# A change to a kernel

A Trainium2 kernel in raw Bass. Each change is traced through the code before it is run; then its result is given, and at the end why.

## The inputs

From the reference program:

~~~python
kernel_name = 'mk_gnn_resnorm_d4_gnn_r64_c579d6'
~~~

The reference program's inputs, by name, type and shape:

~~~text
x: float32 [100000, 64]
src: int32 [25000]
dst: int32 [25000]
edge_attr_2: float32 [25000, 2]
L0_gnn_proj_cosim: float32 [64, 64]
L0_gnn_W_ffn: float32 [64, 64]
L0_gnn_b_ffn: float32 [64]
L1_gnn_W_fc: float32 [64, 64]
L1_gnn_W_attn: float32 [1, 386]
L1_gnn_W_edge: float32 [2, 2]
L1_gnn_W_e2n: float32 [64, 2]
L1_gnn_W_m1: float32 [64, 64]
L1_gnn_W_m2: float32 [64, 64]
L2_gnn_W: float32 [64, 256]
L2_gnn_att_src: float32 [1, 4, 64]
L2_gnn_att_dst: float32 [1, 4, 64]
L2_gnn_bias: float32 [64]
L3_gnn_W1: float32 [128, 64]
L3_gnn_b1: float32 [64]
L3_gnn_W2: float32 [64, 64]
L3_gnn_b2: float32 [64]
~~~

## The kernel

This version passes the check below. Parts that the changes do not touch are left out, as marked.

~~~python
import numpy as np
from contextlib import ExitStack
from functools import partial
import concourse.bass as bass
from concourse import mybir
N, D, E = 100000, 64, 25000
SE = 1024
NS = (E + SE - 1) // SE
EP = NS * SE
LASTC = E - (NS - 1) * SE
HW = 512
NG = N // SE
RC = EP // 128
HEADS = 4
EPS = 1e-5
# ... lines 16 to 20 left out
A = mybir.AluOpType
ACT = mybir.ActivationFunctionType
AX = mybir.AxisListType.X
# ... lines 24 to 28 left out
def merge(*streams):
    at = [[next(g), i, g] for i, g in enumerate(streams)]
# ... lines 31 to 44 left out
def together(*parts):
    return lambda T, s, par, k: merge(*(part(T, s, par, k) for part in parts))
def pipelined(eng, S, *stages, unrolled=False):
    def slot(first, i):
        going = []
        for d, stage in reversed(list(enumerate(stages))):
            s = first - d
            if s >= 0 and (i is not None or s < NS):
                at_s, turn = (s, 0) if i is None else (2 * i + s, i)
                if stage is not None:
                    going.append(stage(of(S, s % 2), at_s, s % 2, turn + (s // 2 + 1)))
        side_by_side(*going)
    lead = len(stages) // 2 * 2
    turns = 0 if unrolled else (NS - lead) // 2
    for t in range(lead):
        slot(t, None)
    if not unrolled:
        with eng.Fori(0, turns) as i:
            slot(lead, i)
            slot(lead + 1, i)
    for t in range(lead + 2 * turns, NS + len(stages) - 1):
        slot(t, None)
def paced(eng, S, nodes, owns, unrolled=False):
    def slot(first, i):
        going = []
        for d, stage in reversed(list(enumerate(nodes))):
            n = first - d
            if n >= 0 and stage is not None:
                at_n, turn = (n, 0) if i is None else (4 * i + n, 2 * i)
                if not isinstance(at_n, int) or at_n < 2 * NS:
                    going.append(stage(of(S, n % 2), at_n, n % 2, turn + (n // 2 + 1)))
        going = [g for g in going if g]
        for d, stage in owns:
            s = (first - d) // 2
            if (first - d) % 2 == 0 and s >= 0 and (i is not None or s < NS):
                at_s, turn = (s, 0) if i is None else (2 * i + s, i)
                going.append(stage(of(S, "_own%d" % (s % 2)), at_s, s % 2, turn + (s // 2 + 1)))
        side_by_side(*going)
    lead, turns = 8, 0 if unrolled else 9
    for t in range(lead):
        slot(t, None)
    if not unrolled:
        with eng.Fori(0, turns) as i:
            for t in range(4):
                slot(lead + t, i)
    for t in range(lead + 4 * turns, 2 * NS + 6):
        slot(t, None)
# ... lines 92 to 95 left out
def per_row(t):
    return t.rearrange("p (j o) -> p j o", o=1).to_broadcast([128, 8, D])
def rows(t):
    return t.rearrange("p (j f) -> p j f", f=D)
def build(nc, a, out):
    ctx = ExitStack()
    with ctx:
# ... lines 103 to 116 left out
        table = [dram(f"table{k}", [2 * EP, D]) for k in range(4)]
# ... lines 118 to 121 left out
        XD = sb("XD", [128, NS * HW])
        XS = sb("XS", [128, NS * HW])
        SAME = sb("SAME", [128, NS * HW], U8)
        MORE = sb("MORE", [128, NS * HW], U8)
# ... lines 126 to 132 left out
        GB = sb("GB", [128, 2, HW])
# ... lines 134 to 142 left out
        W = [[work[:, (par * NW + i) * HW:(par * NW + i + 1) * HW] for i in range(NW)] for par in range(2)]
        wk = W[0]
        XN = sb("XN", [128, 2, HW])
# ... lines 146 to 152 left out
        center = sb("center", [128, 128])
# ... lines 154 to 158 left out
        chain = sb("chain", [128, 128])
# ... lines 160 to 170 left out
        P = [ctx.enter_context(nc.psum_tensor(f"P{i}", [128, HW], F32)) for i in range(8)]
        BN = [[P[4 * par][:, :], P[4 * par + 2][:, :], P[4 * par + 3][:, :]] for par in range(2)]
        bff, relub, bias2, b1, b2, eps_t, eps_2 = (vec[:, i:i + 1] for i in (0, 1, 2, 4, 5, 6, 7))
# ... lines 174 to 178 left out
        bias_row = sb("bias_row", [128, D])
        inv_scale, about, shift = (vec[:, i:i + 1] for i in (8, 9, 11))
# ... lines 181 to 202 left out
        S, SA = Sems("su_"), Sems("a_")
# ... lines 204 to 210 left out
        before, grow, rest = XS[:, 0:RC].bitcast(I32), XS[:, 256:256 + RC], XS[:, 512:512 + RC]
        with nc.Block() as block:
# ... lines 213 to 215 left out
            def _(sp):
# ... lines 217 to 246 left out
                sp.dma_start(table[0][EP:2 * EP, :].rearrange("(s p j) f -> p s (j f)", p=128, j=8),
                             XN[:, 0:1, :].to_broadcast([128, NS, HW])).then_inc(S("init"), 16)
                sp.wait_ge(S("init"), 16)
            @block.gpsimd
            def _(pool):
                pool.iota(row_i[:, :].rearrange("p (s j) -> p s j", j=8), [[SE, NS], [1, 8]], base=0,
                          channel_multiplier=8).then_inc(S("iota"), 1)
                pool.memset(XN[:, 0, :], 0.0).then_inc(S("fill"), 1)
# ... lines 255 to 258 left out
            def _(dve):
                step = [0]
                def link(ins):
                    step[0] += 1
                    ins.then_inc(S("dve"), 1)
                    dve.wait_ge(S("dve"), step[0])
# ... lines 265 to 307 left out
                for side in range(2):
                    link(dve.tensor_tensor(Pr, Wsb, Att[:, side * 256:(side + 1) * 256], A.mult))
                    link(dve.tensor_reduce(sml[:, side * 4:side * 4 + 4], Pr.rearrange("p (h d) -> p h d", h=HEADS), AX, A.add))
                link(dve.tensor_tensor(sml[:, 8:12], sml[:, 0:4], sml[:, 4:8], A.add))
                for h in range(2):
                    lo, hi = h * 64, h * 64 + 64
                    cols = lambda base: two_l[lo:hi, base + h:base + h + 7:2]
# ... lines 315 to 331 left out
                link(dve.tensor_copy(chain[:, :], P[4][:, 0:128]))
                link(dve.tensor_reduce(red[:, 0:1], bias_row[:, :], AX, A.add))
                link(dve.tensor_scalar(red[:, 1:2], red[:, 0:1], 1.0 / D, None, A.mult))
                link(dve.tensor_scalar(bias_row[:, :], bias_row[:, :], red[:, 1:2], None, A.subtract))
            @block.tensor
            def _(pe):
                pe.wait_ge(S("folded"), 1)
                pe.matmul(P[0][:, 0:128], center[:, :], IW, start=True, stop=True)
# ... lines 340 to 349 left out
                pe.matmul(P[4][:, 0:128], wk[0][:, 0:128], center[:, :], start=True, stop=True).then_inc(S("pe"), 1)
            @block.scalar
            def _(act):
                act.wait_ge(S("blocks_zero"), 1)
                for lo in (0, 64):
                    for t, name in blocks:
                        act.dma_start(t[lo:lo + 64, lo:lo + 64], a[name]).then_inc(S("block_load"), 16)
                    for k in range(HEADS):
                        act.dma_start(wh[k][lo:lo + 64, lo:lo + 64], a["w2l"][:, k * D:(k + 1) * D]).then_inc(S("block_load"), 16)
# ... lines 359 to 361 left out
        def at(t, s):
            return t[:, bass.ds(s * HW, HW)]
        def rows_of(t, first):
            return t[bass.ds(first, SE), :].rearrange("(p j) f -> p (j f)", p=128)
        def gather_rounds(pool, S, look, table_k):
            for s in range(NS):
                par = s % 2
                pool.wait_ge(S(f"slot_free{par}"), s // 2 + 1)
                for j in filled(s):
                    pool.indirect_dma_start(GA[:, par, j * D:(j + 1) * D], None, table_k,
                                            bass.IndirectOffsetOnAxis(ap=look[:, s * 8 + j:s * 8 + j + 1], axis=0)
                                            ).then_inc(S(f"gathered{par}"), 16)
        def transpose4(pe, dst, src):
            for q in range(4):
                ins = pe.transpose(dst[:, q * 128:(q + 1) * 128], src[:, q * 128:(q + 1) * 128], ident[:, :])
            return ins
# ... lines 378 to 388 left out
        def norm_pe(pe, T, s, par, k, far=False):
            yield 0
            pe.wait_ge(T("u"), k)
            for q in range(4):
                ins = pe.matmul(norm_bank(par, far)[:, q * 128:(q + 1) * 128], W[par][4][:, q * 128:(q + 1) * 128], center[:, :],
                                start=True, stop=True)
            ins.then_inc(T("centred"), 1)
        def back_pe(pe, T, s, par, k):
            yield 0
# ... lines 398 to 403 stand in the diff
        def norm_act(act, T, s, par, k, far=False):
            yield 1
            act.wait_ge(T("centred"), k)
            act.activation(W[par][5], norm_bank(par, far)[:, :], ACT.Square).then_inc(T("square"), 1)
            yield 3
            act.wait_ge(T("variance"), k)
            act.activation(small[:, par, 8:16], small[:, par, 0:8], ACT.Sqrt, scale=1.0 / D, bias=eps_t).then_inc(T("deviation"), 1)
        def norm_dve(dve, T, s, par, k, free="stored", count=None, far=False):
            yield 2
            dve.wait_ge(T("square"), k)
            dve.tensor_reduce(small[:, par, 0:8], rows(W[par][5]), AX, A.add).then_inc(T("variance"), 1)
            yield 4
            dve.wait_ge(T("deviation"), k)
            dve.reciprocal(small[:, par, 16:24], small[:, par, 8:16]).then_inc(T("rstd"), 1)
            dve.wait_ge(T("rstd"), k)
            count = 16 * k if count is None else count
# ... lines 420 to 429 stand in the diff
            sp.dma_start(rows_of(table_k, s * SE), W[par][6]).then_inc(T("stored"), 16)
        def storing(sp, S):
            for par in range(2):
                sp.sem_inc(S(f"stored{par}"), 16)
        def all_stored(sp, S):
            sp.wait_ge(S("stored0"), 16 * (NS // 2 + 2))
            sp.wait_ge(S("stored1"), 16 * (NS // 2 + 1))
        BACK = [W[0][5], W[1][5]]
        def pass_back(dve, S, run=None):
            dve.memset(car[:, :], 0.0).then_inc(S("car0"), 1)
            dve.wait_ge(S("car0"), 1)
            for par in range(2):
                dve.sem_inc(S(f"back_free{par}"), 1)
            def body(s, par, k, n):
                dve.wait_ge(S(f"back_free{par}"), k)
                settle(dve, S("settled"))
                B = BACK[par]
                for h in (1, 0):
                    lo, hi = 64 * h, 64 * h + 64
                    other = slice(64 - lo, 128 - lo)
                    x, more = (at(t, (NS - 1) - s)[lo:hi, :] for t in (XD, MORE))
                    dve.tensor_tensor_scan(B[lo:hi, ::-1], more, x, car[lo:hi, :], A.mult, A.add).then_inc(S(f"back{h}"), 1)
                    dve.wait_ge(S(f"back{h}"), n)
                    dve.tensor_copy(car[other, :], B[lo:hi, 0:1]).then_inc(S(f"back_carry{h}"), 1)
                    dve.wait_ge(S(f"back_carry{h}"), n)
            if run is None:
                supers(dve, body)
            else:
                def stage(T, s, par, k):
                    yield 0
                    body(s, par, k, 2 * k - 1 + par)
                run(stage)
            dve.wait_ge(S("back_free0"), NS // 2 + 2)
            dve.wait_ge(S("back_free1"), NS // 2 + 1)
        def keep_back(act, S, s, par, n):
            act.wait_ge(S("back_carry0"), n)
            act.activation(at(XD, (NS - 1) - s), BACK[par], ACT.Copy).then_inc(S(f"back_free{par}"), 1)
        def zero_carry(dve, S, value=0.0):
            dve.memset(car[:, :], value).then_inc(S("carry_start"), 1)
            dve.wait_ge(S("carry_start"), 1)
        def sm(par, k, n=1):
            return SMALL[par][:, k * 8:(k + n) * 8]
        def root(act, T, par, dst, src, name):
            act.activation(sm(par, dst), sm(par, src), ACT.Sqrt, scale=1.0 / D, bias=eps_t).then_inc(T(name), 1)
        def double_root(act, T, par, dst, src, name):
            act.activation(sm(par, dst), sm(par, src), ACT.Sqrt, scale=(1.0 + EPS) / D, bias=eps_2).then_inc(T(name), 1)
        def dense_pe(pe, T, par, k, b):
            VT = W[par][0]
            yield b
            pe.wait_ge(T("vt"), k)
            if not (isinstance(k, int) and k == 1):
                pe.wait_ge(T("y0"), k - 1)
            for w, p in ((center, BN[par][1]), (chain, BN[par][2])):
                for q in range(4):
                    ins = pe.matmul(p[:, q * 128:(q + 1) * 128], VT[:, q * 128:(q + 1) * 128], w[:, :], start=True, stop=True)
                ins.then_inc(T("dense_mm"), 1)
        def dense_square(act, T, par, k, b):
            yield b
            act.wait_ge(T("dense_mm"), 2 * k)
            act.activation(W[par][1], BN[par][1], ACT.Square).then_inc(T("sq1"), 1)
        def dense_sum(dve, T, par, k, b):
            yield b
            dve.wait_ge(T("sq1"), k)
            dve.tensor_reduce(sm(par, 0), rows(W[par][1]), AX, A.add).then_inc(T("ss1"), 1)
        def biased(dve, T, par, k):
            Y = W[par][2]
            dve.tensor_tensor(rows(Y), rows(BN[par][2]), per_row(sm(par, 2)), A.mult).then_inc(T("y0"), 1)
            dve.wait_ge(T("y0"), k)
            dve.tensor_tensor(rows(Y), rows(Y), bias_row[:, :].rearrange("p (o f) -> p o f", o=1).to_broadcast([128, 8, D]),
                              A.add).then_inc(T("y"), 1)
        def node_load(sp, T, par, k, first):
            yield 0
            sp.wait_ge(T("xn_free"), k)
            sp.dma_start(XNS[par], rows_of(a["x"], first)).then_inc(T("xn"), 16)
        def node_store(sp, T, par, k, first):
            yield 2
            sp.wait_ge(T("out_ready"), k)
            sp.dma_start(rows_of(out, first), W[par][3]).then_inc(T("out_stored"), 16)
        def node_pe0(pe, T, n, par, k):
# ... lines 509 to 512 left out
            pe.sem_inc(T("xn_free"), 1)
        def node_pe1(pe, T, n, par, k):
            yield from dense_pe(pe, T, par, k, 0)
        def node_act0(act, T, n, par, k):
            yield 4
            act.wait_ge(T("xt"), k)
            act.activation(W[par][0], BN[par][0], ACT.Identity, bias=relub).then_inc(T("vt"), 1)
        def node_act1(act, T, n, par, k):
            yield from dense_square(act, T, par, k, 3)
        def node_act2(act, T, n, par, k):
# ... lines 523 to 525 left out
        def node_act3(act, T, n, par, k):
            yield 0
            act.wait_ge(T("y"), k)
            act.activation(W[par][4], W[par][2], ACT.Square).then_inc(T("sq2"), 1)
# ... lines 530 to 532 left out
        def node_dve2(dve, T, n, par, k):
# ... lines 534 to 536 left out
            dve.reciprocal(sm(par, 2), sm(par, 2)).then_inc(T("r1"), 1)
            dve.wait_ge(T("r1"), k)
            biased(dve, T, par, k)
        def node_dve3(dve, T, n, par, k):
            yield 1
            dve.wait_ge(T("sq2"), k)
            dve.tensor_reduce(sm(par, 4), rows(W[par][4]), AX, A.add).then_inc(T("ss2"), 1)
            yield 3
            dve.wait_ge(T("sd2"), k)
            dve.reciprocal(sm(par, 5), sm(par, 5)).then_inc(T("r2"), 1)
            dve.wait_ge(T("r2"), k)
            dve.wait_ge(T("out_stored"), 16 * k)
            dve.tensor_tensor(rows(W[par][3]), rows(W[par][2]), per_row(sm(par, 5)), A.mult).then_inc(T("out_ready"), 1)
        NODES = 2 * NS
        def is_node(n, base):
            return not isinstance(n, int) or base + n <= NG
        def is_last(n, base):
# ... lines 554 to 564 stand in the diff
                if is_last(n, base):
                    yield 2
                    sp.wait_ge(S(f"out_stored{1 - par}"), 16 * ((n + 1) // 2 + 1))
# ... lines 568 to 585 stand in the diff
            LO, XO = (g[:, :, :].rearrange("p a c -> p (a c)")[:, 0:K * RC].rearrange("p (h c) -> p h c", h=K) for g in (GA, GB))
            half = [work[:, 4096 + i * 512:4096 + i * 512 + K * RC // 2].bitcast(BF16) for i in range(PARTS)]
            rest = work[:, 4096 + 6 * 512:4096 + 6 * 512 + K * RC]
            all_ = lambda m: m[:, :].rearrange("p (o c) -> p o c", o=1).to_broadcast([128, K, RC])
            by_head = lambda rows_: rows_.rearrange("h (p c) -> p h c", p=128)
            N_PARTS = 2 + own
            @block.sync
            def _(sp):
                for t, lo in ((L, 0), (T, K), (LO, 2 * K))[:N_PARTS]:
                    sp.dma_start(t, by_head(logits[lo:lo + K, :])).then_inc(S("load"), 16)
                for part in range(PARTS):
                    sp.wait_ge(S("weights"), part + 1)
                    sp.dma_start(by_head(weights[part * K:(part + 1) * K, :]),
                                 half[part].rearrange("p (h c) -> p h c", h=K)).then_inc(S("store"), 16)
                sp.wait_ge(S("store"), 16 * PARTS)
            up_in, down_in = carry[0:K, 0:129], carry[0:K, 256:385]
            @block.vector
            def _(dve):
                step = [0]
                def link(ins):
                    step[0] += 1
                    ins.then_inc(S("dve"), 1)
                    dve.wait_ge(S("dve"), step[0])
                def whole_runs():
                    for i, mask in enumerate((row_neg, row_low, row_same, row_more)):
                        link(dve.tensor_reduce(red[:, i:i + 1], mask[:, :], AX, A.min))
                        link(dve.tensor_copy(runs[:, i * HEADS:(i + 1) * HEADS], red[:, i:i + 1].to_broadcast([128, HEADS])))
                def scans(src, up, down, up_mask, down_mask, op0, op1, start, r):
                    def every(begin_up, begin_down):
                        for h in range(K):
                            dve.tensor_tensor_scan(up[:, h, :], up_mask[:, :], src[:, h, :], begin_up(h), op0, op1)
                        for h in range(K):
                            ins = dve.tensor_tensor_scan(down[:, h, ::-1], down_mask[:, ::-1], src[:, h, ::-1], begin_down(h), op0, op1)
                        link(ins)
# ... lines 620 to 639 left out
                dve.wait_ge(S("load"), 16 * N_PARTS)
# ... lines 641 to 663 left out
                link(dve.reciprocal(R, R))
# ... lines 665 to 679 left out
            def _(pe):
                if not own:
                    pe.wait_ge(S("runs"), 1)
                    for i in range(4):
                        ins = pe.transpose(P[2][0:HEADS, 128 * i:128 * i + 128], runs[:, HEADS * i:HEADS * (i + 1)], ident[:, :])
                    ins.then_inc(S("run_rows"), 1)
                for r in range(2):
                    pe.wait_ge(S("ends"), r + 1)
                    for i in range(2):
                        ins = pe.transpose(P[0][0:K, 128 * i:128 * i + 128], ends[:, HEADS * i:HEADS * i + K], ident[:, :])
                    ins.then_inc(S("ends_row"), 1)
# ... lines 691 to 693 left out
        with nc.Block() as block:
# ... lines 695 to 703 left out
            def _(pe):
                def edge(T, s, par, k):
# ... lines 706 to 711 left out
                    transpose4(pe, ends_bank(par, 1), GB[:, par, :]).then_inc(T("ends_fm"), 1)
# ... lines 713 to 717 left out
                    pe.sem_inc(T("slot_free"), 1)
# ... lines 719 to 722 left out
                def lookup(T, s, par, k):
                    yield 1
                    pe.wait_ge(T("steps"), k)
                    pe.wait_ge(T("emb"), k)
                    for h in range(2):
# ... lines 728 to 730 left out
                        for q in range(4):
                            for part in range(2):
                                ins = pe.matmul(block_of(par, q), steps(par)[:, h * HW + q * 128:h * HW + (q + 1) * 128],
# ... lines 734 to 737 left out
            def _(act):
                def edge(T, s, par, k):
                    bank = ends_bank(par, 0), ends_bank(par, 1)
# ... lines 741 to 756 left out
                    act.activation(W[par][6], bank[1], ACT.Copy).then_inc(T("emb"), 1)
                def norms(T, s, par, k):
# ... lines 759 to 764 left out
                    act.activation(W[par][1], W[par][2], ACT.Square).then_inc(T("sq2"), 1)
# ... lines 766 to 770 left out
            def _(dve):
                zero_carry(dve, SA)
                for par in range(2):
                    dve.sem_inc(SA(f"cols_free{par}"), 1)
                    dve.sem_inc(SA(f"src_free{par}"), 1)
                def edge(T, s, par, k):
# ... lines 777 to 780 left out
                    dve.tensor_tensor(at(MORE, s), cols[:, par, HW:0:-1], cols[:, par, HW + 1:1:-1], A.is_equal).then_inc(T("mask"), 1)
                    yield 2
                    dve.wait_ge(T("mask"), k)
                    dve.sem_inc(T("cols_free"), 1)
                    dve.wait_ge(T("ends"), k)
                    dve.tensor_tensor(V, at(XS, s), at(XD, s), A.subtract).then_inc(T("v"), 1)
                    dve.wait_ge(T("v"), k)
                    seg_scan(dve, T, k, V, F, at(SAME, s), A.mult, A.add)
                def norms(T, s, par, k):
# ... lines 790 to 792 left out
                    dve.reciprocal(sm(par, 1, 2), sm(par, 1, 2)).then_inc(T("r1"), 1)
# ... lines 794 to 796 left out
                    dve.tensor_tensor(rows(W[par][4]), rows(BN[par][1]), per_row(sm(par, 2)), A.mult).then_inc(T("o12"), 1)
# ... lines 798 to 800 left out
                    dve.tensor_reduce(sm(par, 4), rows(W[par][1]), AX, A.add).then_inc(T("ss2"), 1)
                    yield 6
                    dve.wait_ge(T("sd2"), k)
                    dve.reciprocal(sm(par, 5), sm(par, 5)).then_inc(T("r2"), 1)
                    dve.wait_ge(T("r2"), k)
                    dve.tensor_tensor(rows(W[par][5]), rows(W[par][2]), per_row(sm(par, 5)), A.mult).then_inc(T("out_ready"), 1)
                def lookup(T, s, par, k):
# ... lines 808 to 811 left out
                    dve.sem_inc(T("src_free"), 1)
                    for h in range(2):
# ... lines 814 to 817 left out
                        for q in range(4):
                            col = bass.ds(s * 8 + (h * 4 + q), 1)
                            for test, into, spare in ((A.is_le, count, 0), (A.is_equal, equal, 7)):
                                ins = dve.scalar_tensor_tensor(W[par][spare].bitcast(BF16)[:, q * RC:(q + 1) * RC], block_of(par, q)[:, 0:RC], src_f[:, col], unit_row[:, :],
                                                               test, A.mult, accum_out=into[:, col])
                        ins.then_inc(T("ranked"), 1)
                pipelined(dve, SA, None, edge, together(norms, lookup))
            @block.sync
            def _(sp):
                for par in range(2):
                    sp.sem_inc(SA(f"out_stored{par}"), 48)
                storing(sp, SA)
                def load(T, s, par, k):
                    yield 0
                    sp.wait_ge(T("cols_free"), k)
                    for h in range(2):
                        sp.dma_start(cols[64 * h:64 * h + 64, par, :],
                                     a["dst_pad"][bass.ds(s * SE + h * HW, HW + 2)].rearrange("(o c) -> o c", o=1)
                                     .to_broadcast([64, HW + 2])).then_inc(T("cols"), 16)
                def edge(T, s, par, k):
                    yield 0
                    sp.wait_ge(T("src_free"), k)
                    sp.dma_start(SRC[par], a["src_pad"][bass.ds(s * SE, SE)].rearrange("(o c) -> o c", o=1)
                                 .to_broadcast([128, SE])).then_inc(T("src_wide"), 16)
                    yield from store_table(sp, T, table[0], s, par, k, 6)
                def dense(T, s, par, k):
                    yield 7
                    sp.wait_ge(T("o12"), k)
                    for i in range(2):
                        sp.dma_start(rows_of(table[i + 1], s * SE + EP), W[par][3 + i]).then_inc(T("out_stored"), 16)
                    sp.wait_ge(T("out_ready"), k)
                    sp.dma_start(rows_of(table[3], s * SE + EP), W[par][5]).then_inc(T("out_stored"), 16)
                pipelined(sp, SA, load, edge, dense)
# ... lines 851 to 855 left out
        with nc.Block() as block:
            @block.vector
            def _(dve):
                step = [0]
                def link(ins):
                    step[0] += 1
                    ins.then_inc(SB("dve"), 1)
                    dve.wait_ge(SB("dve"), step[0])
                link(dve.tensor_reduce(red[:, 0:2], stat[:, 0:2, :], AX, A.add))
                dve.nop().then_inc(SB("sums"), 1)
# ... lines 866 to 872 left out
                for i, n in enumerate((128, HW, SE)):
# ... lines 874 to 889 left out
                link(dve.reciprocal(inv_scale, red[:, 5:6]))
                link(dve.memset(car[:, :], 0.0))
            @block.tensor
            def _(pe):
                pe.wait_ge(SB("sums"), 1)
                pe.matmul(P[0][:, 0:2], ones[:, :], red[:, 0:2], start=True, stop=True).then_inc(SB("all"), 1)
            @block.scalar
            def _(act):
                act.wait_ge(SB("all"), 1)
# ... lines 899 to 904 stand in the diff
                gather_rounds(pool, S0, look_i, table[0])
            @block.vector
            def _(dve):
                def gate(T, s, par, k):
                    yield 0
# ... lines 910 to 916 stand in the diff
                    dve.wait_ge(T("gate"), k)
                    dve.wait_ge(T("sums_fm"), k)
                    dve.tensor_tensor(V, P[4 * par][:, :], W[par][2], A.mult).then_inc(T("v"), 1)
                    dve.wait_ge(T("v"), k)
                    seg_scan(dve, T, k, V, F, at(SAME, s), A.mult, A.add)
# ... lines 922 to 937 stand in the diff
                    pe.matmul(bank, total[:, :], W[par][1], start=True, stop=True).then_inc(T("logit"), 1)
                def sums(T, s, par, k):
                    bank = P[4 * par][:, :]
                    yield 0
                    pe.wait_ge(T("gathered"), landed(s, k))
                    transpose4(pe, bank, GA[:, par, :]).then_inc(T("sums_fm"), 1)
                    pe.wait_ge(T("sums_fm"), k)
                    pe.sem_inc(T("slot_free"), 1)
# ... lines 946 to 958 stand in the diff
                def sums(T, s, par, k):
# ... lines 960 to 971 stand in the diff
        ROW = [W[par][6] for par in range(2)]
        own_bank = lambda par: P[4 * par + 1]
        whole = lambda s, last: not (isinstance(s, int) and s == last)
        with nc.Block() as block:
            @block.gpsimd
            def _(pool):
                gather_rounds(pool, S1, look_i, table[1])
            @block.vector
            def _(dve):
# ... lines 981 to 983 left out
                for par in range(2):
                    dve.sem_inc(S1(f"eat_free{par}"), 1)
                def cube(side):
                    def stage(T, s, par, k):
                        if side == 0 and isinstance(s, int) and s == 0:
                            yield -1
                            dve.wait_ge(S1("first_mean"), 1)
                            dve.tensor_scalar(about, own_bank(0)[:, 0:1], -1.0 / HW, None, A.mult).then_inc(S1("about"), 1)
                        yield 4
                        tile = (s, (NS - 1) - s)[side]
                        n, c = (128, HW) if whole(s, (NS - 1, 0)[side]) else (64, LASTC)
                        SQ = W[par][7 + side][0:n, 0:c]
                        dve.wait_ge(S1(f"square{side}{par}"), k)
# ... lines 997 to 1003 stand in the diff
                    pe.sem_inc(S1(f"slot_free{par}"), 1)
                def states(T, s, par, k):
                    yield 2
                    pe.wait_ge(S1(f"gathered{par}"), landed(s, k))
                    if not (isinstance(k, int) and k == 1):
# ... lines 1009 to 1011 left out
                    pe.sem_inc(S1(f"slot_free{par}"), 1)
                def src_z(T, s, par, k):
                    yield 2
                    pe.wait_ge(S1(f"fm_kept{par}"), k)
                    if isinstance(s, int) and s == 0:
                        pe.matmul(own_bank(0)[:, 0:1], wfc[:, :], stat[:, 2, 0:1], start=True, stop=True).then_inc(S1("first_mean"), 1)
                        pe.wait_ge(S1("about"), 1)
                    pe.matmul(own_bank(par)[:, :], wfc[:, :], at(XS, s), start=True, stop=True).then_inc(S1(f"z0{par}"), 1)
                def dst_z(T, s, par, k):
# ... lines 1021 to 1023 left out
                    pe.matmul(own_bank(par)[:, :], wfc[:, :], at(XD, (NS - 1) - s), start=True, stop=True).then_inc(S1(f"z1{par}"), 1)
                def logits(T, s, par, k):
                    yield 3
                    pe.wait_ge(S1(f"cube1{par}"), k)
                    pe.wait_ge(S1(f"eat{par}"), k * 32)
                    pe.matmul(own_bank(par)[0:4, :], one_l[:, 8:12], EAT[par], start=True, stop=False)
                    pe.matmul(own_bank(par)[0:4, :], one_l[:, 0:4], at(XS, s), start=False, stop=False)
# ... lines 1031 to 1037 stand in the diff
                    if (n, c) == (128, HW):
                        return act.activation(out, src, ACT.Copy, accum_out=column)
                    act.activation(W[0][8 if src is BACK[0] else 7][0:n, 0:c], src[0:n, 0:c], ACT.Copy, accum_out=column)
                    return act.activation(out, src, ACT.Copy)
                def states(T, s, par, k):
                    yield 2
# ... lines 1044 to 1046 left out
                    kept(at(XD, r_), BACK[par], n, c, stat[0:n, 3, bass.ds(r_, 1)]).then_inc(S1(f"back_free{par}"), 1)
# ... lines 1048 to 1050 left out
                    kept(at(XS, s), own_bank(par)[:, :], n, c, stat[0:n, 2, bass.ds(s, 1)]).then_inc(S1(f"fm_kept{par}"), 1)
                def square(side):
                    def stage(T, s, par, k):
                        yield 4
                        tile = (s, (NS - 1) - s)[side]
                        n, c = (128, HW) if whole(s, (NS - 1, 0)[side]) else (64, LASTC)
                        act.wait_ge(S1(f"z{side}{par}"), k)
                        act.activation(W[par][7 + side][0:n, 0:c], own_bank(par)[0:n, 0:c], ACT.Square, bias=about[0:n, :],
                                       accum_out=stat[0:n, 4 + 2 * side, bass.ds(tile, 1)]).then_inc(S1(f"square{side}{par}"), 1)
                    return stage
                def logits(T, s, par, k):
                    yield 6
                    act.wait_ge(S1(f"logit{par}"), k)
# ... lines 1064 to 1070 stand in the diff
                    yield 1
                    sp.wait_ge(S1(f"eat_free{par}"), k)
                    for h in range(2):
                        sp.dma_start(EAT[par][64 * h:64 * h + 2, :], a["attr"][:, bass.ds(s * SE + h * HW, HW)]).then_inc(S1(f"eat{par}"), 16)
                def logits(T, s, par, k):
                    yield 3
                    sp.wait_ge(S1(f"row{par}"), k)
# ... lines 1078 to 1084 stand in the diff
        def load_attributes(sp, T, s, par):
            for h in range(2):
                sp.dma_start(W[par][1][64 * h:64 * h + 2, :], a["attr"][:, bass.ds(s * SE + h * HW, HW)]).then_inc(T("eat"), 16)
        def load_weights(sp, T, w, par, s):
            for h in range(2):
                sp.dma_start(weight_rows[par][h:2 * w.shape[0]:2, :], w[:, bass.ds(s * SE + h * HW, HW)]).then_inc(T("weights"), 16)
        S2 = Sems("e_")
        with nc.Block() as block:
            @block.vector
            def _(dve):
                step = [0]
                def link(ins):
                    step[0] += 1
                    ins.then_inc(S2("dve"), 1)
                    dve.wait_ge(S2("dve"), step[0])
                link(dve.tensor_reduce(red[:, 0:2], stat[:, 2:4, :], AX, A.add))
                dve.nop().then_inc(S2("sums"), 1)
                link(dve.tensor_reduce(red[:, 20:24], stat[:, 4:8, :], AX, A.add))
# ... lines 1103 to 1110 left out
                link(dve.scalar_tensor_tensor(zs, n.to_broadcast([128, 2]), about, P[1][:, 2:4], A.mult, A.add))
# ... lines 1112 to 1135 left out
                link(dve.tensor_reduce(red[:, 28:29], red[:, 16:20], AX, A.add))
# ... lines 1137 to 1147 left out
            def _(pe):
                pe.wait_ge(S2("sums"), 1)
# ... lines 1150 to 1163 left out
        with nc.Block() as block:
            @block.sync
            def _(sp):
                storing(sp, S3)
                def load(T, s, par, k):
# ... lines 1169 to 1172 left out
                pipelined(sp, S3, load, None, None, lambda T, s, par, k: store_table(sp, T, table[2], s, par, k, 6))
                all_stored(sp, S3)
            @block.tensor
            def _(pe):
                pe.wait_ge(S3("start"), 1)
                def message(T, s, par, k):
                    yield 0
                    pe.matmul(P[4 * par][:, :], wfc[:, :], at(XS, s), start=True, stop=False)
# ... lines 1181 to 1186 left out
            def _(dve):
# ... lines 1188 to 1190 left out
                for par in range(2):
                    dve.sem_inc(S3(f"in_free{par}"), 1)
                dve.sem_inc(S3("start"), 1)
                zero_carry(dve, S3)
                def message(T, s, par, k):
# ... lines 1196 to 1200 left out
                    dve.sem_inc(T("in_free"), 1)
                def summed(T, s, par, k):
# ... lines 1203 to 1205 left out
                    dve.tensor_tensor(W[par][4], at(XD, s), F, A.add).then_inc(T("u"), 1)
# ... lines 1207 to 1217 left out
        with nc.Block() as block:
# ... lines 1219 to 1225 left out
            def _(pe):
                for par in range(2):
                    pe.sem_inc(S4(f"slot_free{par}"), 1)
                    pe.sem_inc(S4(f"read{par}"), 1)
                def states(T, s, par, k):
# ... lines 1231 to 1236 left out
                def logits(T, s, par, k):
# ... lines 1238 to 1244 left out
            def _(act):
                def states(T, s, par, k):
# ... lines 1247 to 1251 left out
                def logits(T, s, par, k):
# ... lines 1253 to 1258 left out
            def _(sp):
                for par in range(2):
                    sp.sem_inc(S4(f"row_free{par}"), 1)
                def logits(T, s, par, k):
# ... lines 1263 to 1280 left out
        with nc.Block() as block:
            @block.sync
            def _(sp):
                storing(sp, S5)
                def load(T, s, par, k):
# ... lines 1286 to 1312 left out
            def _(pe):
                for par in range(2):
                    pe.sem_inc(S5(f"weights_free{par}"), 1)
                def message(T, s, par, k):
                    base = HEADS * (k - 1)
# ... lines 1318 to 1339 left out
            def _(act):
                def kept(T, s, par, k):
                    base = HEADS * (k - 1)
# ... lines 1343 to 1353 left out
        with nc.Block() as block:
# ... lines 1355 to 1413 left out
                    dve.tensor_scalar(FIN, MX, -FMAX, FMAX, A.max, A.min).then_inc(T("clipped"), 1)
# ... lines 1415 to 1424 left out
            def _(pe):
                for par in range(2):
                    pe.sem_inc(S6(f"slot_free{par}"), 1)
                def stream(T, s, par, k):
                    bank = [P[4 * par + i][:, :] for i in range(2)]
# ... lines 1430 to 1442 left out
                def emb(T, s, par, k):
# ... lines 1444 to 1495 left out
~~~

## The check

Each version is built for the chip and then run in the instruction-level simulator with its race detector on. The run must end, and the outputs must be finite and agree with the reference within bounds. A version can fail by a data race, a semaphore race, a deadlock, NaN or inf, wrong values, a read of memory that it has not written, or a refusal by the build. The simulator fills memory that was never written with NaN and refuses most reads of bytes that still belong to an earlier tile.

## Change 1, to the kernel above

~~~diff
--- before.py
+++ after.py
@@ -398,6 +398,11 @@
             pe.wait_ge(T("emb"), k)
             pe.wait_ge(T("kept"), k)
             transpose4(pe, P[4 * par + 3], W[par][6]).then_inc(T("x_fm"), 1)
+        def back_pe_shared(pe, S, T, s, par, k):
+            yield 0
+            pe.wait_ge(T("emb"), k)
+            pe.wait_ge(S(f"kept{1 - par}"), k + par)
+            transpose4(pe, P[3], W[par][6]).then_inc(T("x_fm"), 1)
         def keeping(dve, S):
             for par in range(2):
                 dve.sem_inc(S(f"kept{par}"), 1)
@@ -420,10 +425,10 @@
             if not isinstance(count, int) or count > 0:
                 dve.wait_ge(T(free), count)
             dve.tensor_tensor(rows(W[par][6]), rows(norm_bank(par, far)[:, :]), per_row(small[:, par, 16:24]), A.mult).then_inc(T("emb"), 1)
-        def back_dve(dve, T, s, par, k, step=1):
+        def back_dve(dve, T, s, par, k, step=1, bank=None):
             yield step
             dve.wait_ge(T("x_fm"), k)
-            dve.scalar_tensor_tensor(at(XD, s), at(MORE, s), 0.0, P[4 * par + 3][:, ::-1], A.is_equal, A.mult).then_inc(T("kept"), 1)
+            dve.scalar_tensor_tensor(at(XD, s), at(MORE, s), 0.0, P[4 * par + 3 if bank is None else bank][:, ::-1], A.is_equal, A.mult).then_inc(T("kept"), 1)
         def store_table(sp, T, table_k, s, par, k, step=0):
             yield step
             sp.wait_ge(T("emb"), k)
@@ -554,11 +559,11 @@
             return isinstance(n, int) and base + n == NG
         def first_of(n, base):
             return N - SE if is_last(n, base) else (n + base) * SE
-        def only(base, *stages):
+        def only(base, *stages, even=False):
             def of_node(stage):
-                return lambda T, n, par, k: stage(T, n, par, k) if is_node(n, base) else None
+                return lambda T, n, par, k: stage(T, n, par, k) if is_node(n, base) and not (even and par) else None
             return [stage and of_node(stage) for stage in stages]
-        def nodes_sync(sp, S, base, *owns):
+        def nodes_sync(sp, S, base, *owns, even=False):
             def load(T, n, par, k):
                 yield from node_load(sp, T, par, k, first_of(n, base))
             def store(T, n, par, k):
@@ -568,18 +573,18 @@
                 yield from node_store(sp, T, par, k, first_of(n, base))
             for par in range(2):
                 sp.sem_inc(S(f"out_stored{par}"), 16)
-            paced(sp, S, only(base, load, None, None, None, None, store), owns)
+            paced(sp, S, only(base, load, None, None, None, None, store, even=even), owns)
             count = min(NODES, NG + 1 - base)
-            for par in range(2):
+            for par in range(1 if even else 2):
                 sp.wait_ge(S(f"out_stored{par}"), 16 * ((count + 1 - par) // 2 + 1))
-        def nodes_tensor(pe, S, base, *owns, unrolled=False):
+        def nodes_tensor(pe, S, base, *owns, unrolled=False, even=False):
             for par in range(2):
                 pe.sem_inc(S(f"xn_free{par}"), 1)
-            paced(pe, S, only(base, None, partial(node_pe0, pe), partial(node_pe1, pe)), owns, unrolled)
-        def nodes_scalar(act, S, base, *owns):
-            paced(act, S, only(base, None, partial(node_act0, act), partial(node_act1, act), partial(node_act2, act), partial(node_act3, act)), owns)
-        def nodes_vector(dve, S, base, *owns):
-            paced(dve, S, only(base, None, None, None, partial(node_dve2, dve), partial(node_dve3, dve)), owns)
+            paced(pe, S, only(base, None, partial(node_pe0, pe), partial(node_pe1, pe), even=even), owns, unrolled)
+        def nodes_scalar(act, S, base, *owns, even=False):
+            paced(act, S, only(base, None, partial(node_act0, act), partial(node_act1, act), partial(node_act2, act), partial(node_act3, act), even=even), owns)
+        def nodes_vector(dve, S, base, *owns, even=False):
+            paced(dve, S, only(base, None, None, None, partial(node_dve2, dve), partial(node_dve3, dve), even=even), owns)
         def softmax_rows(block, S, logits, weights, K, slope, own):
             view = lambda i: work[:, i * 1024:i * 1024 + K * RC].rearrange("p (h c) -> p h c", h=K)
             L, T, R, X = (view(i) for i in range(4))
@@ -899,6 +904,10 @@
                 act.activation(red[:, 2:4], P[0][:, 0:2], ACT.Sqrt).then_inc(SB("norms"), 1)
         SB.done()
         S0 = Sems("c_")
+        NX, NV = ([g[:, par, :] for par in range(2)] for g in (XN, GB))
+        NA, NB = P[5][:, :], P[7][:, :]
+        def tile_before(par, k):
+            return 1 - par, k - 1 + par
         with nc.Block() as block:
             @block.gpsimd
             def _(pool):
@@ -910,7 +919,7 @@
                     dve.tensor_tensor(W[par][0], at(XS, s), at(XD, s), A.mult).then_inc(T("product"), 1)
                     yield 4
                     dve.wait_ge(T("logit"), k)
-                    dve.tensor_scalar(W[par][2], P[4 * par + 1][:, :], -5.0, 5.0, A.max, A.min).then_inc(T("clipped"), 1)
+                    dve.tensor_scalar(W[par][2], P[1][:, :], -5.0, 5.0, A.max, A.min).then_inc(T("clipped"), 1)
                 def sums(T, s, par, k):
                     V, F = W[par][8], W[par][7]
                     yield 1
@@ -922,16 +931,41 @@
                     yield 4
                     dve.wait_ge(T("ffn"), k)
                     dve.tensor_tensor(W[par][4], at(XD, s), W[par][3], A.add).then_inc(T("u"), 1)
+                def node_first(T, s, par, k):
+                    yield 3
+                    dve.wait_ge(T("node_sq1"), k)
+                    dve.tensor_reduce(sm(par, 3), rows(NX[par]), AX, A.add).then_inc(T("node_ss1"), 1)
+                    yield 5
+                    dve.wait_ge(T("node_sd1"), k)
+                    dve.reciprocal(sm(par, 4), sm(par, 4)).then_inc(T("node_r1"), 1)
+                    dve.wait_ge(T("node_r1"), k)
+                    dve.tensor_tensor(rows(NV[par]), rows(NB), per_row(sm(par, 4)), A.mult).then_inc(T("node_y0"), 1)
+                    dve.wait_ge(T("node_y0"), k)
+                    dve.tensor_tensor(rows(NV[par]), rows(NV[par]), bias_row[:, :].rearrange("p (o f) -> p o f", o=1).to_broadcast([128, 8, D]),
+                                      A.add).then_inc(T("node_y"), 1)
+                def node_second(T, s, par, k):
+                    yield 1
+                    dve.wait_ge(T("node_sq2"), k)
+                    dve.tensor_reduce(sm(par, 5), rows(W[par][5]), AX, A.add).then_inc(T("node_ss2"), 1)
+                    yield 3
+                    dve.wait_ge(T("node_sd2"), k)
+                    dve.reciprocal(sm(par, 6), sm(par, 6)).then_inc(T("node_r2"), 1)
+                    dve.wait_ge(T("node_r2"), k)
+                    dve.tensor_tensor(rows(NV[par]), rows(NV[par]), per_row(sm(par, 6)), A.mult).then_inc(T("node_out"), 1)
                 keeping(dve, S0)
-                pipelined(dve, S0, gate, sums, partial(norm_dve, dve), partial(back_dve, dve))
+                pipelined(dve, S0, gate, sums, together(partial(norm_dve, dve), node_first),
+                          together(partial(back_dve, dve, bank=3), node_second))
             @block.tensor
             def _(pe):
                 for par in range(2):
                     pe.sem_inc(S0(f"slot_free{par}"), 1)
                 def gate(T, s, par, k):
-                    bank = P[4 * par + 1][:, :]
+                    bank = P[1][:, :]
                     yield 1
                     pe.wait_ge(T("product"), k)
+                    if not (isinstance(s, int) and s == 0):
+                        older, turn = tile_before(par, k)
+                        pe.wait_ge(S0(f"clipped{older}"), turn)
                     pe.matmul(bank, proj[:, :], W[par][0], start=True, stop=True).then_inc(T("cos"), 1)
                     yield 3
                     pe.wait_ge(T("relu"), k)
@@ -946,13 +980,30 @@
                     yield 2
                     pe.wait_ge(T("scan1"), k)
                     pe.matmul(bank, wffn[:, :], W[par][7], start=True, stop=True).then_inc(T("ffn_mm"), 1)
-                pipelined(pe, S0, gate, sums, partial(norm_pe, pe), partial(back_pe, pe))
+                def node_turn(T, s, par, k):
+                    yield 4
+                    pe.wait_ge(T("node_x"), 16 * k)
+                    older, turn = tile_before(par, k)
+                    if not (isinstance(s, int) and s == 0):
+                        pe.wait_ge(S0(f"node_sq1{older}"), turn)
+                    transpose4(pe, NA, NX[par]).then_inc(T("node_xt"), 1)
+                def node_dense(T, s, par, k):
+                    yield 1
+                    older, turn = tile_before(par, k)
+                    pe.wait_ge(T("node_vt"), k)
+                    if not (isinstance(s, int) and s == 0):
+                        pe.wait_ge(S0(f"node_y0{older}"), turn)
+                    for w, p in ((center, NA), (chain, NB)):
+                        for q in range(4):
+                            ins = pe.matmul(p[:, q * 128:(q + 1) * 128], NV[par][:, q * 128:(q + 1) * 128], w[:, :], start=True, stop=True)
+                    ins.then_inc(T("node_mm"), 1)
+                pipelined(pe, S0, gate, together(sums, node_turn), together(partial(norm_pe, pe), node_dense), partial(back_pe_shared, pe, S0))
             @block.scalar
             def _(act):
                 def gate(T, s, par, k):
                     yield 2
                     act.wait_ge(T("cos"), k)
-                    act.activation(W[par][1], P[4 * par + 1][:, :], ACT.Relu, scale=inv_scale).then_inc(T("relu"), 1)
+                    act.activation(W[par][1], P[1][:, :], ACT.Relu, scale=inv_scale).then_inc(T("relu"), 1)
                     yield 5
                     act.wait_ge(T("clipped"), k)
                     act.activation(W[par][2], W[par][2], ACT.Exp).then_inc(T("gate"), 1)
@@ -960,12 +1011,45 @@
                     yield 3
                     act.wait_ge(T("ffn_mm"), k)
                     act.activation(W[par][3], P[4 * par][:, :], ACT.Relu, bias=bff).then_inc(T("ffn"), 1)
-                pipelined(act, S0, gate, sums, partial(norm_act, act))
+                def node_start(T, s, par, k):
+                    yield 6
+                    act.wait_ge(T("node_xt"), k)
+                    act.wait_ge(T("node_stored"), 16 * k)
+                    act.activation(NV[par], NA, ACT.Identity, bias=relub).then_inc(T("node_vt"), 1)
+                def node_first(T, s, par, k):
+                    yield 2
+                    act.wait_ge(T("node_mm"), k)
+                    act.activation(NX[par], NA, ACT.Square).then_inc(T("node_sq1"), 1)
+                    yield 4
+                    act.wait_ge(T("node_ss1"), k)
+                    act.activation(sm(par, 4), sm(par, 3), ACT.Sqrt, scale=(1.0 + EPS) / D, bias=eps_2).then_inc(T("node_sd1"), 1)
+                def node_second(T, s, par, k):
+                    yield 0
+                    act.wait_ge(T("node_y"), k)
+                    act.wait_ge(T("variance"), k)
+                    act.activation(W[par][5], NV[par], ACT.Square).then_inc(T("node_sq2"), 1)
+                    yield 2
+                    act.wait_ge(T("node_ss2"), k)
+                    act.activation(sm(par, 6), sm(par, 5), ACT.Sqrt, scale=(1.0 + EPS) / D, bias=eps_2).then_inc(T("node_sd2"), 1)
+                pipelined(act, S0, gate, together(sums, node_start), together(partial(norm_act, act), node_first), node_second)
             @block.sync
             def _(sp):
+                def node_load(T, s, par, k):
+                    yield 0
+                    if not (isinstance(k, int) and k == 1):
+                        sp.wait_ge(T("node_ss1"), k - 1)
+                    sp.dma_start(NX[par], rows_of(a["x"], (2 * s + 1) * SE)).then_inc(T("node_x"), 16)
+                def node_store(T, s, par, k):
+                    yield 4
+                    sp.wait_ge(T("node_out"), k)
+                    sp.dma_start(rows_of(out, (2 * s + 1) * SE), NV[par]).then_inc(T("node_stored"), 16)
                 storing(sp, S0)
-                pipelined(sp, S0, None, None, lambda T, s, par, k: store_table(sp, T, table[1], s, par, k, 6))
+                for par in range(2):
+                    sp.sem_inc(S0(f"node_stored{par}"), 16)
+                pipelined(sp, S0, node_load, None, lambda T, s, par, k: store_table(sp, T, table[1], s, par, k, 6), node_store)
                 all_stored(sp, S0)
+                sp.wait_ge(S0("node_stored0"), 16 * (NS // 2 + 2))
+                sp.wait_ge(S0("node_stored1"), 16 * (NS // 2 + 1))
         S0.done()
         S1 = Sems("d_")
         EAT = [GB[:, par, :] for par in range(2)]
@@ -997,7 +1081,7 @@
                         dve.scalar_tensor_tensor(SQ, own_bank(par)[0:n, 0:c], about[0:n, :], SQ, A.add, A.mult,
                                                  accum_out=stat[0:n, 5 + 2 * side, bass.ds(tile, 1)]).then_inc(S1(f"cube{side}{par}"), 1)
                     return stage
-                pass_back(dve, S1, lambda stage: nodes_vector(dve, S1, 0, (2, stage), (3, cube(0)), (4, cube(1))))
+                pass_back(dve, S1, lambda stage: nodes_vector(dve, S1, 0, (2, stage), (3, cube(0)), (4, cube(1)), even=True))
             @block.tensor
             def _(pe):
                 for par in range(2):
@@ -1031,7 +1115,7 @@
                     pe.matmul(own_bank(par)[0:4, :], one_l[:, 4:8], at(XD, (NS - 1) - s), start=False, stop=True).then_inc(S1(f"logit{par}"), 1)
                     pe.wait_ge(S1(f"logit{par}"), k)
                     pe.sem_inc(S1(f"eat_free{par}"), 1)
-                nodes_tensor(pe, S1, 0, (2, states), (3, src_z), (4, dst_z), (5, logits), unrolled=True)
+                nodes_tensor(pe, S1, 0, (2, states), (3, src_z), (4, dst_z), (5, logits), unrolled=True, even=True)
             @block.scalar
             def _(act):
                 def kept(out, src, n, c, column):
@@ -1064,7 +1148,7 @@
                     if not (isinstance(k, int) and k == 1):
                         act.wait_ge(S1(f"row_stored{par}"), 32 * (k - 1))
                     act.activation(ROW[par][0:4, :], own_bank(par)[0:4, :], ACT.Copy).then_inc(S1(f"row{par}"), 1)
-                nodes_scalar(act, S1, 0, (2, states), (3, square(0)), (4, square(1)), (5, logits))
+                nodes_scalar(act, S1, 0, (2, states), (3, square(0)), (4, square(1)), (5, logits), even=True)
             @block.sync
             def _(sp):
                 def attributes(T, s, par, k):
@@ -1078,7 +1162,7 @@
                     for i, tile in enumerate((s, (NS - 1) - s)):
                         sp.dma_start(logit1_d[i, bass.ds(tile * SE, SE)].rearrange("(a c) -> a c", a=2),
                                      ROW[par][2 * i:2 * i + 2, :]).then_inc(S1(f"row_stored{par}"), 16)
-                nodes_sync(sp, S1, 0, (2, attributes), (6, logits))
+                nodes_sync(sp, S1, 0, (2, attributes), (6, logits), even=True)
                 for par in range(2):
                     sp.wait_ge(S1(f"row_stored{par}"), 32 * (NS // 2 + 1 - par))
         S1.done()
~~~

### Trace

1. Hunks in order:
- `back_pe_shared`: transposes all tiles into P[3] behind the other parity's `kept`.
- `back_dve`: `bank` argument.
- `only` and the `nodes_*` helpers: `even=True` drops odd-parity nodes.
- Block c_ names: `NX`=XN, `NV`=GB, `NA`=P[5], `NB`=P[7], `tile_before`.
- c_ vector: gate reads P[1]; `node_first` and `node_second` added, using sm columns 3 to 6.
- c_ tensor: gate on P[1] behind `clipped`; `node_turn`, `node_dense`.
- c_ scalar: gate on P[1]; `node_start`, `node_first`, `node_second`; W[par][5] reused.
- c_ sync: `node_load`, `node_store`, two final waits.
- Block d_: four calls gain `even=True`.

2. Constants. E=25000 gives NS=25, so c_ tiles are 0..24 and NODES=50. c_ handles node (2s+1), rows 1024 up to 51199, inside N=100000. d_ with base 0 and `even` handles 0,2,...,48. Together they cover 0..49 once each. NG=97, so `is_last` never fires at base 0.

3. Trip counts. Scalar and sync now have four stages, like vector and tensor: lead=4, turns=(25-4)//2=10, slots 0..3, loop slots 4..23, tail 24..27. In the loop i=9, first=5 gives s=23; the tail starts with 24. With four stages the first loop slot handles s=4,3,2,1. No tile is lost. Inside the loop s and k are expressions, so the `isinstance` guards leave every wait in.

4. P[3], shared. Does `pe.wait_ge(S(f"kept{1 - par}"), k + par)` name the preceding tile? `keeping` gives each parity 1. Tile 0: kept1>=1, the initial value. Tile 1: kept0>=2, tile 0 copied. Tile 2 (k=2): kept1>=2, tile 1 copied. Tile 24 (k=13): kept1>=13, tiles 1..23 copied. The DVE read of P[3] therefore finishes before each rewrite. W[par][6] is rewritten two tiles later, after DVE's own `dve.wait_ge(T("x_fm"), k)`; that holds.

5. P[1], shared. Tile s=1 (par 1, k=1) waits clipped0>=1; s=2 waits clipped1>=1; s=24 (k=13) waits clipped1>=12. Each is exactly the preceding tile. Within a tile, the second matmul waits `relu`, so ACT's read is done before it, and `clipped` marks the last read.

6. P[5], used twice per tile: transpose, `node_vt` read, centre matmul, `node_sq1` read. `node_dense` waits `node_vt`, so the transpose is consumed. The next tile's `node_turn` waits `node_sq1{older}`. On PE, slot t runs dense of t-2 at position 1 and turn of t-1 at position 4, which matches that wait. P[7] is rewritten only after `node_y0{older}`, its sole read. `node_mm` sits on the last of eight matmuls; the Trainium skill's TensorE page says matmuls complete in program order, so it covers both banks.

7. Does another c_ stage still use P[5] or P[7]? Gate left P[5] and back left P[7] in this diff; sums uses P[0], P[4]. `norm_bank` is among the omitted lines, so its banks are not proved here; no printed line places it at 5 or 7.

8. NX[par]. Load k>=2 waits `node_ss1` k-1, the last reader; the Square overwrites it only after transpose, `node_vt` and `node_mm`. First loads (tiles 0 and 1) need no wait inside the block, and the printed earlier users of XN are the zero-fill memset and the zero-fill DMA, the latter waited by `sp.wait_ge(S("init"), 16)`.

9. NV[par]. `node_start` waits `node_stored` 16*k: initial 16 for k=1, and for k=2 tile 0's store. PE reads it before `node_mm`; y0 follows `node_sd1`, which follows `node_ss1`, `node_sq1` and `node_mm`. y is behind `node_y0`; sq2 behind `node_y`; the in-place out behind `node_r2`. The store waits `node_out`. GB's next printed user is EAT in d_, after the final waits: parity 0 has 13 tiles, 16*14 = 16*(12+2); parity 1 has 12, 16*13. Both counts are met exactly.

10. W[par][5], shared by norm and node squares. `node_second` waits `variance` k, so the norm square has been read. The next norm square of that parity comes two tiles later: ACT has by then waited `node_ss2` for the older tile. No overwrite under a reader.

11. sm columns. Norm holds small columns 0:24; the node path starts at 3*8=24. sm3 is rewritten after DVE saw `node_sd1`. sm4 is rewritten by ACT for tile t+2 in slot t+4, after it waited `node_y` of t in slot t+3. sm6 is rewritten after `node_start` of t+2 saw tile t's store, hence `node_out`. sm6 needs columns 48:56; SMALL's allocation is omitted, so its width cannot be read.

12. Deadlock, slot t. SP: load t waits ss1 of t-2 (DVE position 3), then stores t-3, then the table. DVE: product t; back and ss2 of t-3, scan t-1; variance t-2; out t-3 and ss1 t-2; emb, u, clip; y t-2. ACT: sq2 t-3; square t-2; sd2 t-3, sq1 t-2, relu t; deviation, ffn; sd1 t-2; exp t; start t-1. PE: back, norm, sum transposes; dense t-2, cos t; ffn; logit; turn t-1.
The suspicious one: ACT start t-1 needs the store of t-3, which on SP sits behind load t. Load t needs ss1 t-2, fed by sq1, earlier on ACT; out t-3 needs sd2, also earlier. `node_xt` needs PE turn t-1, which needs sq1 t-2, earlier. Dense t-2 needs `node_vt` from slot t-1 and y0 t-3 from slot t-1. Every edge points backward, so there is no cycle.

13. Values. The node path repeats the centre/chain/bias sequence of `dense_pe` and `biased`. Both roots use (1+EPS)/D with eps_2, the form of `double_root`. The old calls in `node_act2` and `node_act3` are omitted, so equality is not confirmable; for two successive norms that form is right: var+eps*(var+eps).

14. d_ with `even`. par is an int, and filtered stages return None, removed by `going = [g for g in going if g]`. Final wait: count 50, parity 0: 16*(51//2+1)=416, equal to 16 + 25*16. Parity 1 is not awaited. The own stages use semaphore names of their own and no printed wait names an odd node's.

15. Operands. DVE instructions take at most one PSUM input (NB with sm, P[3] with MORE); ACT reads P[5]; GpSimd touches no PSUM. DMA touches only SBUF and DRAM.

16. Weighing. No printed fault appears. The riskiest access is P[5], rewritten twice per tile; `pe.wait_ge(S0(f"node_sq1{older}"), turn)` and the `node_vt` wait close it. Residual risk lies in SMALL's width, `norm_bank` and the second root's constants. The forecast is a pass.

Verdict before the run: it passes the check (chance of passing: 79 in 100).

### Result

The version passed the check. It also gave the right result on a Trainium2 chip.

## Why change 1 passed

A near version deadlocked:

~~~text
DeadlockException: Deadlock detected!
simulate(): machine quiescent with 8 timeline(s) still parked — deadlock:
  Core 0: SP waits for DVE, DVE waits for PE, PE waits for ACT, ACT waits for SP.
  The program has branches, so an instruction said to be still to come may never run.
  Core 0: SP is stuck at I-4174 (DMACopy, kernel.py:1038): c_node_ss21 (Sem162) is 0 and must be >= 1. DVE I-3458 (TensorReduce, kernel.py:949) would add 1, but comes 2 instructions after I-13200, where DVE is stuck; 2 more instructions would add to it.
[cut]
~~~

From that version to this one (the hunks that bear on the fault; 3 others are left out):

~~~diff
--- before.py
+++ after.py
@@ -947,6 +947,6 @@
                     yield 1
                     dve.wait_ge(T("node_sq2"), k)
-                    dve.tensor_reduce(sm(par, 5), rows(NX[par]), AX, A.add).then_inc(T("node_ss2"), 1)
-                    yield 4
+                    dve.tensor_reduce(sm(par, 5), rows(W[par][5]), AX, A.add).then_inc(T("node_ss2"), 1)
+                    yield 3
                     dve.wait_ge(T("node_sd2"), k)
                     dve.reciprocal(sm(par, 6), sm(par, 6)).then_inc(T("node_r2"), 1)
@@ -988,5 +988,7 @@
                         pe.wait_ge(S0(f"node_sq1{older}"), turn)
                     transpose4(pe, NA, NX[par]).then_inc(T("node_xt"), 1)
-                    yield 5
+                def node_dense(T, s, par, k):
+                    yield 1
+                    older, turn = tile_before(par, k)
                     pe.wait_ge(T("node_vt"), k)
                     if not (isinstance(s, int) and s == 0):
@@ -1011,13 +1013,13 @@
                     act.activation(W[par][3], P[4 * par][:, :], ACT.Relu, bias=bff).then_inc(T("ffn"), 1)
                 def node_start(T, s, par, k):
-                    yield 4
+                    yield 6
                     act.wait_ge(T("node_xt"), k)
                     act.wait_ge(T("node_stored"), 16 * k)
                     act.activation(NV[par], NA, ACT.Identity, bias=relub).then_inc(T("node_vt"), 1)
                 def node_first(T, s, par, k):
-                    yield 0
+                    yield 2
                     act.wait_ge(T("node_mm"), k)
                     act.activation(NX[par], NA, ACT.Square).then_inc(T("node_sq1"), 1)
-                    yield 3
+                    yield 4
                     act.wait_ge(T("node_ss1"), k)
                     act.activation(sm(par, 4), sm(par, 3), ACT.Sqrt, scale=(1.0 + EPS) / D, bias=eps_2).then_inc(T("node_sd1"), 1)
@@ -1025,6 +1027,7 @@
                     yield 0
                     act.wait_ge(T("node_y"), k)
-                    act.activation(NX[par], NV[par], ACT.Square).then_inc(T("node_sq2"), 1)
-                    yield 3
+                    act.wait_ge(T("variance"), k)
+                    act.activation(W[par][5], NV[par], ACT.Square).then_inc(T("node_sq2"), 1)
+                    yield 2
                     act.wait_ge(T("node_ss2"), k)
                     act.activation(sm(par, 6), sm(par, 5), ACT.Sqrt, scale=(1.0 + EPS) / D, bias=eps_2).then_inc(T("node_sd2"), 1)
@@ -1035,8 +1038,8 @@
                     yield 0
                     if not (isinstance(k, int) and k == 1):
-                        sp.wait_ge(T("node_ss2"), k - 1)
+                        sp.wait_ge(T("node_ss1"), k - 1)
                     sp.dma_start(NX[par], rows_of(a["x"], (2 * s + 1) * SE)).then_inc(T("node_x"), 16)
                 def node_store(T, s, par, k):
-                    yield 7
+                    yield 4
                     sp.wait_ge(T("node_out"), k)
                     sp.dma_start(rows_of(out, (2 * s + 1) * SE), NV[par]).then_inc(T("node_stored"), 16)
~~~

The place most easily broken is the loop SP load, ACT `node_start`, PE, DVE, SP. `node_start` of tile t-1 waits `node_stored` for the store of t-3, and SP issues that store behind load t. So load t may wait only on work that can finish before that `node_start`. `sp.wait_ge(T("node_ss1"), k - 1)` meets this: `node_ss1` of t-2 comes in DVE's slot t, fed by `node_sq1`, which ACT issues earlier in slot t.

The near version waited `node_ss2`, because its second square still wrote `NX[par]`. The message has SP waiting for `c_node_ss21` >= 1: load 3, in slot 3, wants tile 1's sum, which DVE issues in slot 4. Likely, from the lines: DVE waits in slot 4 for PE's `x_fm`; PE sits in slot 3 at `node_vt` of tile 2; ACT sits at `node_stored` for tile 0's store; SP holds that store behind load 3. Sending the second square to `W[par][5]` behind `variance` makes `node_ss1` the last read of `NX[par]`, so the earlier wait is also safe. The rule, that an engine's later instruction cannot release its earlier wait, is shown by code and message.

The trace in hindsight. The forecast was right. Step 12 decided it: it singled out `node_start` needing a store that "sits behind load t" and placed `node_ss1` of t-2 in the same slot, fed by earlier ACT work. Steps 8 and 10 add the other half: `node_ss1` is the last reader of `NX[par]`, and `variance` frees `W[par][5]`. Recounted: slots 4..23 and tail 24..27, kept1 at 13, 16*14 and 16*13, 416. The pass settles, for the checked run, the doubts resting on left-out lines about the width of SMALL (step 11) and `norm_bank` (step 7); the second root's constants (step 13) it settles only within the check's bounds.

To carry over. When work is interleaved into software-pipelined engine queues, check that a buffer-reuse wait at the head of a slot is released by work that does not depend on anything queued behind that wait. If the wait is moved to an earlier release, check that it still follows the buffer's last read.
